# A change to a kernel

A Trainium2 kernel in raw Bass. Each change is traced through the code before it is run; then its result is given, and at the end why.

## The inputs

From the reference program:

~~~python
kernel_name = 'mk_cond_seq_d2_seqx_r8_49dce4'
~~~

The reference program's inputs, by name, type and shape:

~~~text
x: float32 [32, 32, 128]
cond_2048: float32 [32, 256]
mask_BxS_ik0: int32 [32, 32]
L0_cond_ln_g: float32 [128]
L0_cond_ln_b: float32 [128]
L0_cond_ada_w: float32 [384, 256]
L0_cond_ada_b: float32 [384]
L0_cond_in_proj_w: float32 [512, 128]
L0_cond_conv_w: float32 [256, 4]
L0_cond_conv_b: float32 [256]
L0_cond_x_proj_w: float32 [96, 256]
L0_cond_dt_proj_w: float32 [256, 64]
L0_cond_dt_proj_b: float32 [256]
L0_cond_A_log: float32 [256, 16]
L0_cond_D_param: float32 [256]
L0_cond_out_proj_w: float32 [128, 256]
L1_cond_norm_scale: float32 [128]
L1_cond_norm_bias: float32 [128]
L1_cond_Wq: float32 [128, 128]
L1_cond_bq: float32 [128]
L1_cond_Wk: float32 [128, 128]
L1_cond_bk: float32 [128]
L1_cond_Wv: float32 [128, 128]
L1_cond_bv: float32 [128]
L1_cond_film_emb_W: float32 [256, 256]
L1_cond_film_emb_b: float32 [256]
L1_cond_film_norm_scale: float32 [128]
L1_cond_film_norm_bias: float32 [128]
L1_cond_film_out_W: float32 [128, 128]
L1_cond_film_out_b: float32 [128]
~~~

## The kernel

This version passes the check below. Parts that the changes do not touch are left out, as marked.

~~~python
import concourse.bass as bass
from concourse import mybir
from contextlib import ExitStack
B, S, D = 32, 32, 128
DI, N, R, CONV = 256, 16, 64, 4
HEAD = 8
E = 256
EPS = 1e-5
P = 128
HALVES = DI // P
CHUNKS = 2
CB_ = B // CHUNKS
CT = CB_ * S
TILES = CT // P
TB = P // S
KC = E // P
PARTS = 3
BCR = 2 * N
MASKED = -1e30
# ... lines 20 to 31 left out
def mamba_attention_kernel(nc, x, pack_ada, pack_ssm, pack_att, rows, key_rows, mask_row, mask_tok, film_ob, out):
    fp32, bf16, i32 = mybir.dt.float32, mybir.dt.bfloat16, mybir.dt.int32
    ALU, ACT, AX = mybir.AluOpType, mybir.ActivationFunctionType, mybir.AxisListType
    with ExitStack() as ctx:
        def sb(name, shape, dt=fp32):
            return ctx.enter_context(nc.sbuf_tensor(name, shape, dt))
# ... lines 38 to 50 left out
        key_rhs = sb("key_rhs", [2, B * S])
        mask_row_i = sb("mask_row_i", [1, B * S], i32)
        mask_tok_i = sb("mask_tok_i", [P, CHUNKS * TILES], i32)
# ... lines 54 to 58 left out
        def att(name):
            return att_sb[:, at_att[name][0]:at_att[name][1]]
# ... lines 61 to 74 left out
        film_w = att("film_w").rearrange("p (k e) -> p k e", k=KC)
        heads = att("heads")
        bq_row, bv_row, ones_row = (rows_sb[0:1, i * D:(i + 1) * D] for i in range(3))
        cond_s = sb("cond_s", [P, KC, B])
        adas = sb("adas", [P, 3, B])
        ln_tmp = sb("ln_tmp", [P, B])
        ln_mul = sb("ln_mul", [P, B])
        ln_add = sb("ln_add", [P, B])
        films = sb("films", [P, 2, B])
# ... lines 84 to 90 stand in the diff
        sel = sb("sel", [PARTS * BCR, BCR, P], bf16)
        diag_d = sb("diag_d", [P, HALVES, P])
        valid = sb("valid", [P, CHUNKS * TILES])
        half_neg = sb("half_neg", [P, TILES])
        def per_chunk(name, shape, dt=fp32):
# ... lines 96 to 112 stand in the diff
        g = shared("g", [P, HALVES, CT])
        x1 = shared("x1", [P, TILES, D])
        x1b = shared("x1b", [P, TILES, D])
        x1n = shared("x1n", [P, CT])
        k_max = shared("k_max", [P, CB_])
        k_exp = shared("k_exp", [P, CT])
        k_sum = shared("k_sum", [P, CB_])
        k_den = shared("k_den", [P, CB_])
        k_inv = shared("k_inv", [P, CB_])
        k_soft = shared("k_soft", [P, CT])
        q_max = shared("q_max", [P, TILES * D // HEAD])
        q_exp = shared("q_exp", [P, TILES * D])
        q_sum = shared("q_sum", [P, TILES * D // HEAD])
        q_inv = shared("q_inv", [P, TILES * D // HEAD])
        v_sb = shared("v_sb", [P, TILES, D])
# ... lines 128 to 137 stand in the diff
        state = sb("state", [P, RH, HALVES, CT])
        hc = sb("hc", [P, RC, HALVES, CT])
        y_ps = [pb(f"y_ps{h}", [P, CT]) for h in range(HALVES)]
        c_ps = [pb(f"c_ps{i}", [P, CT]) for i in range(2)]
        b_ps = pb("b_ps", [P, CT])
        w0, w1, w2 = (pb(f"w{i}", [P, CT]) for i in range(3))
# ... lines 144 to 150 stand in the diff
            dtu_ready b_mm b_copied drive_ready decay_ready scan_done c_mm hc_ready y_mm
            g_ready proj_mm gated_ready x1_ready x1b_ready stat1 aggr1 var1 rstd1 hat1 hat1_T x1n_ready
            k_mm k_max_ready k_sub_ready k_exp_ready k_sum_ready k_den_ready k_inv_ready k_soft_ready
            q_mm q_max_ready q_sub_ready q_exp_ready q_sum_ready q_inv_ready v_mm v_ready
            q_T q_cm_ready k_T k_big_ready kv_mm kv_ready y1_mm y1_ready
            stat2 aggr2 var2 rstd2 hat2 hat2_T fm_ready fh_ready fs_ready fo_mm res_ready""".split()
        s = {name: sem(name) for name in names}
        def batches(ap):
            return ap.rearrange("p (b t) -> p b t", t=S)
        def over_steps(ap):
            return ap.unsqueeze(2).broadcast_to([P, CB_, S])
# ... lines 162 to 165 left out
        def mine(c):
            return slice(c * CB_, (c + 1) * CB_)
        def tiled(ap):
            return ap.rearrange("p (t e) -> p t e", e=D)
# ... lines 170 to 184 left out
        def _(gp):
            tt, ts = nc.gpsimd.tensor_tensor, nc.gpsimd.tensor_scalar
            def rstd(k, buf, c):
# ... lines 188 to 191 left out
            def drive_step(i):
                c = i // N
                if i % N == 0:
                    gp.wait_ge(s["dtu_ready"], HALVES * (c + 1))
                gp.wait_ge(s["b_copied"], i + 1)
                if i >= RD:
                    gp.wait_ge(s["scan_done"], i - RD + 1)
                tt(drive[:, i % RD, :, :], dtu[c][:, :, :],
                   b_bc[:, i % RB, :].unsqueeze(1).broadcast_to([P, HALVES, CT]), ALU.mult).then_inc(s["drive_ready"], 1)
            nc.gpsimd.memset(half_neg[:, :], -0.5).then_inc(s["cleared"], 1)
            nc.gpsimd.memset(decay[:, :, :, :].rearrange("p r h (b t) -> p (r h b) t", t=S)[:, :, 0:1], 0.0)\
                .then_inc(s["cleared"], 1)
            nc.gpsimd.memset(key_rhs[:, :], 1.0).then_inc(s["cleared"], 1)
            nc.gpsimd.memset(k_big[:, :, :, :], 0.0).then_inc(s["cleared"], 1)
            rstd(0, ln0, 0)
            gp.wait_ge(ssm_in, 16)
            ts(sel[:, :, :], sel_seed.unsqueeze(2).broadcast_to([PARTS * BCR, BCR, P]), 1.0, 0.0, ALU.mult, ALU.add)\
                .then_inc(s["const_gp"], 1)
            for h in range(HALVES):
                ts(diag_d[:, h, :], ident, d_skip[:, h:h + 1], 0.0, ALU.mult, ALU.add).then_inc(s["const_gp"], 1)
            def late_sums(c):
                gp.wait_ge(s["x1_ready"], c + 1)
# ... lines 214 to 241 stand in the diff
            rstd(2, ln2, 1)
        @block.scalar
        def _(act):
            A = nc.scalar.activation
# ... lines 246 to 248 left out
            A(cond_s[:, :, :].rearrange("p k b -> p (k b)"), cond_in, ACT.Silu).then_inc(s["cond_ready"], 1)
            def conv_start(c):
                for h, bank in enumerate((w1, w2)):
                    act.wait_ge(s["x_mm"], HALVES * c + h + 1)
                    A(u[c][:, h, :], bank[:, :], ACT.Identity, bias=conv_b[:, h:h + 1],
                      scale=conv_w[:, h, CONV - 1:CONV]).then_inc(s["conv_first"], 1)
            def silu_u(c):
                for h in range(HALVES):
                    act.wait_ge(s["conv_tap"], HALVES * (CONV - 1) * c + HALVES * (CONV - 2) + h + 1)
                    A(u[c][:, h, :], u[c][:, h, :], ACT.Silu).then_inc(s["u_ready"], 1)
            def silu_z(c, banks):
                for h, bank in enumerate(banks):
                    act.wait_ge(s["z_mm"], HALVES * c + h + 1)
                    A(z_s[c][:, h, :], bank[:, :], ACT.Silu).then_inc(s["z_ready"], 1)
            def copy_dt_rows(c):
                act.wait_ge(s["dtr_mm"], c + 1)
                A(dt_r[c][:, :], w0[0:R, :], ACT.Copy).then_inc(s["dtr_ready"], 1)
# ... lines 266 to 271 stand in the diff
                    A(sp[c][:, h, :], bank[:, :], ACT.Abs, bias=dt_b[:, h:h + 1]).then_inc(s["sp_abs"], 1)
# ... lines 273 to 278 stand in the diff
                    act.wait_ge(s["sp_exp_ready"], HALVES * c + h + 1)
                    A(sp[c][:, h, :], sp[c][:, h, :], ACT.Ln, bias=1.0).then_inc(s["sp_ready"], 1)
            def decays(i):
                c, n = i // N, i % N
                if n == 0:
                    act.wait_ge(s["dt_ready"], HALVES * (c + 1))
                    act.wait_ge(s["a_ready"], 1)
                    act.wait_ge(s["cleared"], 2)
                if i >= RD:
                    act.wait_ge(s["scan_done"], i - RD + 1)
                for h in range(HALVES):
                    A(batches(decay[:, i % RD, h, :])[:, :, 1:S], batches(dt[c][:, h, :])[:, :, 1:S], ACT.Exp,
                      scale=a_neg[:, h * N + n:h * N + n + 1]).then_inc(s["decay_ready"], 1)
            def copy_b(i):
                act.wait_ge(s["b_mm"], i + 1)
                if i >= RB:
                    act.wait_ge(s["drive_ready"], i - RB + 1)
                A(b_bc[:, i % RB, :], b_ps[:, :], ACT.Copy).then_inc(s["b_copied"], 1)
            def x1_affine(c):
# ... lines 298 to 300 left out
                A(x1n[c][:, :], w1[:, :], ACT.Identity, bias=att("norm_b"), scale=att("norm_s"))\
                    .then_inc(s["x1n_ready"], 1)
            def values(c):
                act.wait_ge(s["v_mm"], c + 1)
# ... lines 305 to 313 stand in the diff
                act.wait_ge(s["q_T"], c + 1)
                A(q_cm[c][:, :], w0[:, :], ACT.Copy).then_inc(s["q_cm_ready"], 1)
                act.wait_ge(s["k_T"], c + 1)
                act.wait_ge(s["cleared"], 4)
                if c:
                    act.wait_ge(s["kv_mm"], TILES * c)
                for j in range(TB):
                    A(k_big[j * S:(j + 1) * S, :, j, :], tiled(w2[j * S:(j + 1) * S, :]), ACT.Copy)\
                        .then_inc(s["k_big_ready"], 1)
            def film_silu(c):
                act.wait_ge(s["fh_ready"], c + 1)
# ... lines 325 to 376 stand in the diff
                for t in range(TILES):
                    V.bn_aggr(buf["mv"][c][:, t, :], buf["stats"][c][:, t, :]).then_inc(s[f"aggr{k}"], 1)
                dve.wait_ge(s[f"aggr{k}"], TILES * (c + 1))
                V.tensor_scalar(buf["var"][c][:, :], buf["mv"][c][:, :, 1:2].rearrange("p t o -> p (t o)"), EPS, None,
                                ALU.add).then_inc(s[f"var{k}"], 1)
            def normalise(k, buf, c, src):
                dve.wait_ge(s[f"rstd{k}"], c + 1)
                for t in range(TILES):
                    V.tensor_scalar(buf["hat"][c][:, t, :], src(t), buf["mv"][c][:, t, 0:1], buf["rstd"][c][:, t:t + 1],
                                    ALU.subtract, ALU.mult).then_inc(s[f"hat{k}"], 1)
            def x_tile(c):
                return lambda t: x_sb[:, c * TILES + t, :]
            def adaptive(c):
# ... lines 390 to 400 stand in the diff
                        else:
                            dve.wait_ge(s["conv_tap"], HALVES * ((CONV - 1) * c + back - 2) + h + 1)
                        V.scalar_tensor_tensor(
                            out=batches(u[c][:, h, :])[:, :, back:S], in0=batches(bank[:, :])[:, :, 0:S - back],
# ... lines 405 to 414 stand in the diff
                    V.tensor_copy(bc_parts[c][r, :], bc_rest[c][r, :]).then_inc(s["bc_mid"], 1)
                dve.wait_ge(s["bc_mid"], 2 * (c + 1))
                V.tensor_tensor(bc_parts[c][r, :], bc_rest[c][r, :], bc_parts[c][r, :], ALU.subtract)\
                    .then_inc(s["bc_ready"], 1)
            def relu_dt(c):
                for h, bank in enumerate((w1, w2)):
# ... lines 421 to 431 stand in the diff
                    V.tensor_tensor(dtu[c][:, h, :], dt[c][:, h, :], u[c][:, h, :], ALU.mult).then_inc(s["dtu_ready"], 1)
            def scan(i):
                dve.wait_ge(s["decay_ready"], HALVES * (i + 1))
                dve.wait_ge(s["drive_ready"], i + 1)
                if i >= RH:
                    dve.wait_ge(s["hc_ready"], i - RH + 1)
                V.tensor_tensor_scan(state[:, i % RH, :, :].rearrange("p h t -> p (h t)"),
                                     decay[:, i % RD, :, :].rearrange("p h t -> p (h t)"),
                                     drive[:, i % RD, :, :].rearrange("p h t -> p (h t)"),
                                     0.0, ALU.mult, ALU.add).then_inc(s["scan_done"], 1)
# ... lines 442 to 449 left out
            def gate_z(c):
                dve.wait_ge(s["y_mm"], N * (c + 1))
                dve.wait_ge(s["z_ready"], HALVES * (c + 1))
                for h in range(HALVES):
                    V.tensor_tensor(g[c][:, h, :], y_ps[h][:, :], z_s[c][:, h, :], ALU.mult).then_inc(s["g_ready"], 1)
            def residual(c):
                dve.wait_ge(s["proj_mm"], c + 1)
                dve.wait_ge(s["gate_ready"], 2)
                V.tensor_tensor(x1[c][:, :, :], tiled(w0[:, :]), gate_tok[:, c * TILES:(c + 1) * TILES, :], ALU.mult)\
                    .then_inc(s["gated_ready"], 1)
# ... lines 460 to 467 stand in the diff
                dve.wait_ge(s["k_max_ready"], c + 1)
                V.tensor_tensor(batches(k_exp[c][:, :]), batches(w2[:, :]), over_steps(k_max[c][:, :]), ALU.subtract)\
                    .then_inc(s["k_sub_ready"], 1)
            def queries(c):
                dve.wait_ge(s["q_mm"], c + 1)
                V.tensor_reduce(q_max[c][:, :], in_heads(w0[:, :]), op=ALU.max, axis=AX.X).then_inc(s["q_max_ready"], 1)
# ... lines 474 to 476 left out
            def key_sums(c):
                dve.wait_ge(s["k_exp_ready"], c + 1)
                V.tensor_reduce(k_sum[c][:, :], batches(k_exp[c][:, :]), op=ALU.add, axis=AX.X).then_inc(s["k_sum_ready"], 1)
# ... lines 480 to 490 left out
            def head_blocks(c, tiles):
                if c:
                    dve.wait_ge(s["y1_mm"], c)
                for t in tiles:
                    bank = (w1, w2, w0, w1)[t]
                    dve.wait_ge(s["kv_mm"], TILES * c + t + 1)
                    V.tensor_tensor(kv[:, t, :, :], tiled(bank[:, :]), heads.unsqueeze(1).broadcast_to([P, TB, D]),
                                    ALU.mult).then_inc(s["kv_ready"], 1)
            def attended(c):
                dve.wait_ge(s["y1_mm"], c + 1)
# ... lines 501 to 515 stand in the diff
                V.tensor_tensor(res[c][:, :, :], tiled(w1[:, :]), x1b[c][:, :, :], ALU.add).then_inc(s["res_ready"], 1)
            dve.wait_ge(x_in[0], 16)
            norm_stats(0, ln0, 0, x_tile(0))
            normalise(0, ln0, 0, x_tile(0))
            dve.wait_ge(s["ada_mm"], 1)
            V.tensor_tensor(adas[:, :, :], w1[:, 0:3 * B].rearrange("p (m b) -> p m b", b=B),
                            ada("ada_b").unsqueeze(2).broadcast_to([P, 3, B]), ALU.add).then_inc(s["ada_biased"], 1)
            dve.wait_ge(s["ada_biased"], 1)
            V.tensor_scalar(ln_tmp[:, :], adas[:, 1, :], 1.0, ada("ln_b"), ALU.add, ALU.mult).then_inc(s["ln_tmp_ready"], 1)
            V.tensor_scalar(ln_mul[:, :], adas[:, 1, :], 1.0, ada("ln_g"), ALU.add, ALU.mult).then_inc(s["ln_affine"], 1)
            dve.wait_ge(s["ln_tmp_ready"], 1)
            V.tensor_tensor(ln_add[:, :], ln_tmp[:, :], adas[:, 0, :], ALU.add).then_inc(s["ln_affine"], 1)
            dve.wait_ge(s["ln_affine"], 2)
            adaptive(0)
            conv_taps(0)
# ... lines 531 to 543 stand in the diff
                    .then_inc(s["film_affine"], 1)
                V.tensor_scalar(film_tmp[:, :], films[:, 0, :], 1.0, att("fnorm_b"), ALU.add, ALU.mult)\
# ... lines 546 to 559 stand in the diff
                if n > 0:
                    weigh(i - 1)
                if c == 0 and n == 0:
                    dve.wait_ge(x_in[1], 16)
                    norm_stats(0, ln0, 1, x_tile(1))
                if c == 0 and n == 1:
# ... lines 566 to 608 stand in the diff
            key_sums(1)
# ... lines 610 to 615 stand in the diff
        @block.tensor
        def _(pe):
            mm = nc.tensor.matmul
            def turn(bank, src, done):
                for t in range(TILES):
                    last = nc.tensor.transpose(bank[:, t * P:(t + 1) * P], src(t), ident)
                last.then_inc(done, 1)
            def in_proj(c):
                pe.wait_ge(s["hat0"], TILES * (c + 1))
                if c:
                    pe.wait_ge(s["bc_rest_ready"], c)
# ... lines 627 to 637 left out
            def project_dt(c):
# ... lines 639 to 641 left out
                for h in range(HALVES):
                    last = mm(w0[0:R, :], xp_dt[:, h, :], u[c][:, h, :], start=(h == 0), stop=(h == HALVES - 1))
# ... lines 644 to 650 left out
            def project_bc(c):
                for h in range(HALVES):
                    last = mm(w0[0:PARTS * BCR, :], xp_bc[:, h, :], u[c][:, h, :], start=(h == 0), stop=(h == HALVES - 1))
                last.then_inc(s["bc_mm"], 1)
            def spread_b(i):
                c, n = i // N, i % N
                if n == 0:
                    pe.wait_ge(s["bc_ready"], c + 1)
                if i == 0:
                    pe.wait_ge(s["const_gp"], 1)
                if i >= 1:
                    pe.wait_ge(s["b_copied"], i)
                mm(b_ps[:, :], sel[:, n, :], bc_parts[c][:, :], start=True, stop=True).then_inc(s["b_mm"], 1)
# ... lines 664 to 668 left out
            def skip_term(c):
# ... lines 670 to 674 left out
                for h in range(HALVES):
                    mm(y_ps[h][:, :], diag_d[:, h, :], u[c][:, h, :], start=True, stop=False)
            def sum_states(i):
                n = i % N
                pe.wait_ge(s["hc_ready"], i + 1)
                for h in range(HALVES):
                    last = mm(y_ps[h][:, :], ident, hc[:, i % RC, h, :], start=False, stop=(n == N - 1))
                last.then_inc(s["y_mm"], 1)
# ... lines 683 to 689 stand in the diff
                for t in range(TILES):
                    for h in range(HALVES):
                        last = mm(w0[:, t * D:(t + 1) * D], g[c][:, h, t * P:(t + 1) * P], out_w[:, h, :],
                                  start=(h == 0), stop=(h == HALVES - 1))
                last.then_inc(s["proj_mm"], 1)
# ... lines 695 to 724 stand in the diff
                pe.wait_ge(s["v_ready"], TILES * (c + 1))
                pe.wait_ge(s["k_big_ready"], TB * (c + 1))
                pe.wait_ge(s["q_cm_ready"], c + 1)
                for t in tiles:
                    bank = (w1, w2, w0, w1)[t]
                    if t == 3:
                        pe.wait_ge(s["kv_ready"], TILES * c + 1)
                    mm(bank[:, :], v_sb[c][:, t, :], k_big[:, t, :, :].rearrange("p j e -> p (j e)"),
                       start=True, stop=True).then_inc(s["kv_mm"], 1)
            def attend(c):
                for t in range(TILES):
                    pe.wait_ge(s["kv_ready"], TILES * c + max(t + 1, 2))
                    for j in range(TB):
                        last = mm(w2[j * S:(j + 1) * S, t * D:(t + 1) * D],
                                  q_cm[c][:, (t * TB + j) * S:(t * TB + j + 1) * S], kv[:, t, j, :],
                                  start=True, stop=True, tile_position=(0, j * S))
                last.then_inc(s["y1_mm"], 1)
            def turn_y(c):
                pe.wait_ge(s["hat2"], TILES * (c + 1))
                turn(w0, lambda t: ln2["hat"][c][:, t, :], s["hat2_T"])
            def film_out(c):
                pe.wait_ge(s["fs_ready"], c + 1)
                for t in range(TILES):
                    last = mm(w1[:, t * D:(t + 1) * D], fh[c][:, t * P:(t + 1) * P], att("fo_w"), start=True, stop=True)
# ... lines 749 to 765 stand in the diff
                for k in range(KC):
                    last = mm(w1[:, m * B:(m + 1) * B], ada_w[:, k, m * D:(m + 1) * D], cond_s[:, k, :],
                              start=(k == 0), stop=(k == KC - 1))
            last.then_inc(s["ada_mm"], 1)
            pe.wait_ge(ssm_in, 16)
            in_proj(0)
            pe.wait_ge(s["ada_biased"], 1)
# ... lines 773 to 782 stand in the diff
                c, n = i // N, i % N
                if i + 1 < CHUNKS * N:
# ... lines 785 to 790 left out
                    sum_states(i - 1)
                if c == 0 and n == 2:
# ... lines 793 to 835 stand in the diff
            film_out(1)
def kernel(**inputs):
# ... lines 838 to 883 left out
~~~

## The check

Each version is built for the chip and then run in the instruction-level simulator with its race detector on. The run must end, and the outputs must be finite and agree with the reference within bounds. A version can fail by a data race, a semaphore race, a deadlock, NaN or inf, wrong values, a read of memory that it has not written, or a refusal by the build. The simulator fills memory that was never written with NaN and refuses most reads of bytes that still belong to an earlier tile.

## Change 1, to the kernel above

~~~diff
--- before.py
+++ after.py
@@ -84,7 +84,6 @@
         film_tmp = sb("film_tmp", [P, B])
         film_mul = sb("film_mul", [P, B])
         film_add = sb("film_add", [P, B])
-        gate_x = sb("gate_x", [P, B * S])
         gate_tok = sb("gate_tok", [P, CHUNKS * TILES, D])
         a_exp = sb("a_exp", [P, HALVES * N])
         a_neg = sb("a_neg", [P, HALVES * N])
@@ -96,17 +95,17 @@
             return [sb(f"{name}{c}", shape, dt) for c in range(CHUNKS)]
         def shared(name, shape, dt=fp32):
             return [sb(name, shape, dt)] * CHUNKS
-        def norm_buffers(name, per_chunk):
-            return {"stats": per_chunk(name + "_stats", [P, TILES, 6]), "mv": per_chunk(name + "_mv", [P, TILES, 2]),
-                    "var": per_chunk(name + "_var", [P, TILES]), "rstd": per_chunk(name + "_rstd", [P, TILES]),
-                    "hat": per_chunk(name + "_hat", [P, TILES, D])}
-        ln0, ln1, ln2 = norm_buffers("ln0", per_chunk), norm_buffers("ln1", shared), norm_buffers("ln2", shared)
-        xn = per_chunk("xn", [P, CT])
+        def norm_buffers(name):
+            return {"stats": shared(name + "_stats", [P, TILES, 6]), "mv": shared(name + "_mv", [P, TILES, 2]),
+                    "var": shared(name + "_var", [P, TILES]), "rstd": shared(name + "_rstd", [P, TILES]),
+                    "hat": shared(name + "_hat", [P, TILES, D])}
+        ln0, ln1, ln2 = norm_buffers("ln0"), norm_buffers("ln1"), norm_buffers("ln2")
+        xn = shared("xn", [P, CT])
         u = per_chunk("u", [P, HALVES, CT])
         z_s = per_chunk("z_s", [P, HALVES, CT])
         bc_parts = per_chunk("bc_parts", [PARTS * BCR, CT], bf16)
-        bc_rest = per_chunk("bc_rest", [PARTS * BCR, CT])
-        dt_r = per_chunk("dt_r", [R, CT])
+        bc_rest = shared("bc_rest", [PARTS * BCR, CT])
+        dt_r = shared("dt_r", [R, CT])
         sp = shared("sp", [P, HALVES, CT])
         dt = per_chunk("dt", [P, HALVES, CT])
         dtu = per_chunk("dtu", [P, HALVES, CT])
@@ -128,10 +127,12 @@
         q_cm = shared("q_cm", [P, CT])
         k_big = sb("k_big", [P, TILES, TB, D])
         kv = sb("kv", [P, TILES, TB, D])
+        gate_x = kv[:, 0:2, :, :].rearrange("p t j e -> p (t j e)")
         y1 = shared("y1", [P, TILES, D])
         fh = shared("fh", [P, CT])
         res = per_chunk("res", [P, TILES, D])
-        RD, RB, RH, RC = 3, 3, 3, 3
+        RD, RB, RH, RC = 4, 5, 3, 3
+        LEAD = 2
         decay = sb("decay", [P, RD, HALVES, CT])
         b_bc = sb("b_bc", [P, RB, CT])
         drive = sb("drive", [P, RD, HALVES, CT])
@@ -144,7 +145,7 @@
         x_in = [sem(f"x_in{c}") for c in range(CHUNKS)]
         ada_in, ssm_in, att_in, row_in, mask_in, out_done = (
             sem(n) for n in ("ada_in", "ssm_in", "att_in", "row_in", "mask_in", "out_done"))
-        names = """cleared const_gp cond_ready ada_mm ada_biased ln_tmp_ready ln_affine gate_spread gate_mm gate_ready film_mm
+        names = """cleared const_gp cond_ready ada_mm ada_biased ln_tmp_ready ln_affine gate_spread gate_mm gate_ready mask_neg film_mm
             film_biased film_affine a_exp_ready a_ready mask_ready
             stat0 aggr0 var0 rstd0 hat0 hat0_T xg_ready xn_ready x_mm z_mm conv_first conv_tap u_ready z_ready
             bc_mm bc_top bc_rest_ready bc_mid bc_ready dtr_mm dtr_ready dt_mm sp_abs sp_relu sp_exp_ready sp_ready dt_ready
@@ -214,28 +215,51 @@
                 gp.wait_ge(row_in, 48)
                 tt(x1b[c][:, :, :], x1[c][:, :, :], film_ob_bc[:, :].unsqueeze(1).broadcast_to([P, TILES, D]),
                    ALU.add).then_inc(s["x1b_ready"], 1)
+            def adaptive_shift(c):
+                gp.wait_ge(s["xg_ready"], c + 1)
+                gp.wait_ge(s["ln_affine"], 2)
+                tt(batches(xn[c][:, :]), batches(xn[c][:, :]), over_steps(ln_add[:, mine(c)]), ALU.add)\
+                    .then_inc(s["xn_ready"], 1)
+            def film_shift(c):
+                gp.wait_ge(s["fm_ready"], c + 1)
+                gp.wait_ge(s["film_affine"], 3)
+                tt(batches(fh[c][:, :]), batches(fh[c][:, :]), over_steps(film_add[:, mine(c)]), ALU.add)\
+                    .then_inc(s["fh_ready"], 1)
             def soft_keys(c):
                 gp.wait_ge(s["k_inv_ready"], c + 1)
                 tt(batches(k_soft[c][:, :]), batches(k_exp[c][:, :]), over_steps(k_inv[c][:, :]), ALU.mult)\
                     .then_inc(s["k_soft_ready"], 1)
+            gp.wait_ge(s["ada_biased"], 1)
+            ts(gate_x.rearrange("p (b t) -> p b t", t=S), adas[:, 2, :].unsqueeze(2).broadcast_to([P, B, S]), 1.0, 0.0,
+               ALU.mult, ALU.add).then_inc(s["gate_spread"], 1)
             gp.dma_start(rows_sb[:, :], rows).then_inc(row_in, 16)
             gp.dma_start(key_lhs[:, :], key_rows).then_inc(row_in, 16)
             gp.dma_start(film_ob_bc[:, :], film_ob.partition_broadcast(P)).then_inc(row_in, 16)
-            drive_step(0)
+            gp.wait_ge(mask_in, 32)
+            ts(key_rhs[0:1, :], mask_row_i[:, :], 1.0, MASKED, ALU.is_equal, ALU.mult).then_inc(s["mask_ready"], 1)
+            ts(valid[:, :], mask_tok_i[:, :], 1.0, -1.0, ALU.is_equal, ALU.mult).then_inc(s["mask_neg"], 1)
+            gp.wait_ge(s["mask_neg"], 1)
+            ts(valid[:, :], valid[:, :], 1.0, 1.0, ALU.mult, ALU.add).then_inc(s["mask_ready"], 1)
+            for i in range(LEAD):
+                drive_step(i)
             for i in range(CHUNKS * N):
                 c, n = i // N, i % N
-                if i + 1 < CHUNKS * N:
-                    drive_step(i + 1)
+                if i + LEAD < CHUNKS * N:
+                    drive_step(i + LEAD)
                 if c == 0 and n == 0:
                     rstd(0, ln0, 1)
-                if c == 1 and n == 2:
+                if c == 0 and n == 2:
+                    adaptive_shift(1)
+                if c == 1 and n == 3:
                     rstd(1, ln1, 0)
-                if c == 1 and n == 6:
+                if c == 1 and n == 8:
                     soft_keys(0)
-                if c == 1 and n == 8:
+                if c == 1 and n == 9:
                     late_sums(0)
-                if c == 1 and n == 12:
+                if c == 1 and n == 13:
                     rstd(2, ln2, 0)
+                if c == 1 and n == 14:
+                    film_shift(0)
             rstd(1, ln1, 1)
             soft_keys(1)
             late_sums(1)
@@ -266,6 +290,11 @@
             def top_bc(c):
                 act.wait_ge(s["bc_mm"], c + 1)
                 A(bc_parts[c][:, :], w0[0:PARTS * BCR, :], ACT.Copy).then_inc(s["bc_top"], 1)
+            def copy_gates():
+                for c in range(CHUNKS):
+                    act.wait_ge(s["gate_mm"], c + 1)
+                    A(gate_tok[:, c * TILES:(c + 1) * TILES, :], tiled(c_ps[c][:, :]), ACT.Copy)\
+                        .then_inc(s["gate_ready"], 1)
             def softplus(c):
                 for h, bank in enumerate((w1, w2)):
                     act.wait_ge(s["dt_mm"], HALVES * c + h + 1)
@@ -273,6 +302,7 @@
                     if c:
                         A(dt[c][:, h, :], bank[:, :], ACT.Relu, bias=dt_b[:, h:h + 1]).then_inc(s["sp_relu"], 1)
                 act.wait_ge(s["sp_abs"], HALVES * (c + 1))
+            def softplus_end(c):
                 for h in range(HALVES):
                     A(sp[c][:, h, :], sp[c][:, h, :], ACT.Exp, scale=-1.0).then_inc(s["sp_exp_ready"], 1)
                 for h in range(HALVES):
@@ -305,9 +335,10 @@
                 for t in range(TILES):
                     A(v_sb[c][:, t, :], tiled(w1[:, :])[:, t, :], ACT.Copy, scale=valid[:, c * TILES + t:c * TILES + t + 1])\
                         .then_inc(s["v_ready"], 1)
-            def soft_exps(c):
+            def key_exp(c):
                 act.wait_ge(s["k_sub_ready"], c + 1)
                 A(k_exp[c][:, :], k_exp[c][:, :], ACT.Exp).then_inc(s["k_exp_ready"], 1)
+            def query_exp(c):
                 act.wait_ge(s["q_sub_ready"], c + 1)
                 A(q_exp[c][:, :], q_exp[c][:, :], ACT.Exp).then_inc(s["q_exp_ready"], 1)
             def turned(c):
@@ -325,52 +356,63 @@
                 A(fh[c][:, :], fh[c][:, :], ACT.Silu).then_inc(s["fs_ready"], 1)
             conv_start(0)
             silu_z(0, y_ps)
+            copy_gates()
             silu_u(0)
             copy_dt_rows(0)
             nc.scalar.preload_act_table_set("natural_log_exp_and_others")
             A(a_exp[:, :], a_log, ACT.Exp).then_inc(s["a_exp_ready"], 1)
             softplus(0)
+            softplus_end(0)
             top_bc(0)
-            decays(0)
-            copy_b(0)
-            copy_b(1)
+            for i in range(3):
+                copy_b(i)
+                if i < LEAD:
+                    decays(i)
             for i in range(CHUNKS * N):
                 c, n = i // N, i % N
-                if i + 2 < CHUNKS * N:
-                    copy_b(i + 2)
-                if i + 1 < CHUNKS * N:
-                    decays(i + 1)
+                if i + 3 < CHUNKS * N:
+                    copy_b(i + 3)
+                if i + LEAD < CHUNKS * N:
+                    decays(i + LEAD)
                 if c == 0 and n == 3:
                     conv_start(1)
-                if c == 0 and n == 6:
+                if c == 0 and n == 7:
+                    silu_u(1)
                     silu_z(1, (w0, w1))
-                    silu_u(1)
                     nc.scalar.preload_act_table_set("natural_log_exp_and_others")
-                if c == 0 and n == 7:
+                if c == 0 and n == 8:
                     copy_dt_rows(1)
-                if c == 0 and n == 8:
+                if c == 0 and n == 9:
                     softplus(1)
-                if c == 0 and n == 9:
+                if c == 0 and n == 10:
+                    softplus_end(1)
+                if c == 0 and n == 11:
                     top_bc(1)
-                if c == 1 and n == 3:
+                if c == 1 and n == 4:
                     x1_affine(0)
-                if c == 1 and n == 5:
+                if c == 1 and n == 6:
+                    key_exp(0)
+                if c == 1 and n == 7:
+                    query_exp(0)
+                if c == 1 and n == 8:
                     values(0)
-                    soft_exps(0)
-                if c == 1 and n == 7:
+                if c == 1 and n == 9:
                     turned(0)
-                if c == 1 and n == 14:
+                if c == 1 and n == 15:
                     film_silu(0)
                     nc.scalar.preload_act_table_set("natural_log_exp_and_others")
             x1_affine(1)
+            key_exp(1)
+            query_exp(1)
             values(1)
-            soft_exps(1)
             turned(1)
             film_silu(1)
         @block.vector
         def _(dve):
             V = nc.vector
             def norm_stats(k, buf, c, src):
+                if k:
+                    dve.wait_ge(s[("", "x1_ready", "y1_ready")[k]], c + 1)
                 for t in range(TILES):
                     V.bn_stats(buf["stats"][c][:, t, :], src(t)).then_inc(s[f"stat{k}"], 1)
                 dve.wait_ge(s[f"stat{k}"], TILES * (c + 1))
@@ -390,11 +432,12 @@
                 dve.wait_ge(s["hat0_T"], c + 1)
                 V.tensor_tensor(batches(xn[c][:, :]), batches(w0[:, :]), over_steps(ln_mul[:, mine(c)]), ALU.mult)\
                     .then_inc(s["xg_ready"], 1)
-                dve.wait_ge(s["xg_ready"], c + 1)
-                V.tensor_tensor(batches(xn[c][:, :]), batches(xn[c][:, :]), over_steps(ln_add[:, mine(c)]), ALU.add)\
-                    .then_inc(s["xn_ready"], 1)
-            def conv_taps(c):
-                for back in range(1, CONV):
+                if c == 0:
+                    dve.wait_ge(s["xg_ready"], c + 1)
+                    V.tensor_tensor(batches(xn[c][:, :]), batches(xn[c][:, :]), over_steps(ln_add[:, mine(c)]), ALU.add)\
+                        .then_inc(s["xn_ready"], 1)
+            def conv_taps(c, backs=range(1, CONV)):
+                for back in backs:
                     for h, bank in enumerate((w1, w2)):
                         if back == 1:
                             dve.wait_ge(s["conv_first"], HALVES * c + h + 1)
@@ -405,10 +448,11 @@
                             scalar=conv_w[:, h, CONV - 1 - back:CONV - back],
                             in1=batches(u[c][:, h, :])[:, :, back:S], op0=ALU.mult, op1=ALU.add)\
                             .then_inc(s["conv_tap"], 1)
-            def split_bc(c):
+            def rest_bc(c):
                 dve.wait_ge(s["bc_top"], c + 1)
                 V.tensor_tensor(bc_rest[c][:, :], w0[0:PARTS * BCR, :], bc_parts[c][:, :], ALU.subtract)\
                     .then_inc(s["bc_rest_ready"], 1)
+            def split_bc(c):
                 dve.wait_ge(s["bc_rest_ready"], c + 1)
                 for part in range(1, PARTS):
                     r = slice(part * BCR, (part + 1) * BCR)
@@ -421,11 +465,12 @@
                     dve.wait_ge(s["sp_abs"], HALVES * c + h + 1)
                     V.tensor_scalar(dt[c][:, h, :], bank[:, :], dt_b[:, h:h + 1], 0.0, ALU.add, ALU.max)\
                         .then_inc(s["sp_relu"], 1)
-            def steps(c):
+            def steps_dt(c):
                 dve.wait_ge(s["sp_relu"], HALVES * (c + 1))
                 for h in range(HALVES):
                     dve.wait_ge(s["sp_ready"], HALVES * c + h + 1)
                     V.tensor_tensor(dt[c][:, h, :], sp[c][:, h, :], dt[c][:, h, :], ALU.add).then_inc(s["dt_ready"], 1)
+            def steps_dtu(c):
                 dve.wait_ge(s["u_ready"], HALVES * (c + 1))
                 for h in range(HALVES):
                     dve.wait_ge(s["dt_ready"], HALVES * c + h + 1)
@@ -460,8 +505,6 @@
                 dve.wait_ge(s["gated_ready"], c + 1)
                 V.tensor_tensor(x1[c][:, :, :], x1[c][:, :, :], x_sb[:, c * TILES:(c + 1) * TILES, :], ALU.add)\
                     .then_inc(s["x1_ready"], 1)
-                dve.wait_ge(s["x1_ready"], c + 1)
-                norm_stats(1, ln1, c, lambda t: x1[c][:, t, :])
             def keys(c):
                 dve.wait_ge(s["k_mm"], c + 1)
                 V.tensor_reduce(k_max[c][:, :], batches(w2[:, :]), op=ALU.max, axis=AX.X).then_inc(s["k_max_ready"], 1)
@@ -501,15 +544,14 @@
                 dve.wait_ge(s["q_inv_ready"], c + 1)
                 V.tensor_tensor(in_heads(y1[c][:, :, :].rearrange("p t e -> p (t e)")), in_heads(w2[:, :]),
                                 over_head(q_inv[c][:, :]), ALU.mult).then_inc(s["y1_ready"], 1)
-                dve.wait_ge(s["y1_ready"], c + 1)
-                norm_stats(2, ln2, c, lambda t: y1[c][:, t, :])
             def film(c):
                 dve.wait_ge(s["hat2_T"], c + 1)
                 V.tensor_tensor(batches(fh[c][:, :]), batches(w0[:, :]), over_steps(film_mul[:, mine(c)]), ALU.mult)\
                     .then_inc(s["fm_ready"], 1)
-                dve.wait_ge(s["fm_ready"], c + 1)
-                V.tensor_tensor(batches(fh[c][:, :]), batches(fh[c][:, :]), over_steps(film_add[:, mine(c)]), ALU.add)\
-                    .then_inc(s["fh_ready"], 1)
+                if c:
+                    dve.wait_ge(s["fm_ready"], c + 1)
+                    V.tensor_tensor(batches(fh[c][:, :]), batches(fh[c][:, :]), over_steps(film_add[:, mine(c)]), ALU.add)\
+                        .then_inc(s["fh_ready"], 1)
             def finish(c):
                 dve.wait_ge(s["fo_mm"], c + 1)
                 dve.wait_ge(s["x1b_ready"], c + 1)
@@ -531,13 +573,13 @@
             dve.wait_ge(s["a_exp_ready"], 1)
             V.tensor_scalar(a_neg[:, :], a_exp[:, :], -1.0, None, ALU.mult).then_inc(s["a_ready"], 1)
             relu_dt(0)
-            steps(0)
+            steps_dt(0)
+            steps_dtu(0)
+            rest_bc(0)
             split_bc(0)
-            def second_constants():
-                V.tensor_copy(gate_x[:, :].rearrange("p (b t) -> p b t", t=S),
-                              adas[:, 2, :].unsqueeze(2).broadcast_to([P, B, S])).then_inc(s["gate_spread"], 1)
+            def film_constants():
                 dve.wait_ge(s["film_mm"], 1)
-                V.tensor_tensor(films[:, :, :], w0[:, 0:2 * B].rearrange("p (m b) -> p m b", b=B),
+                V.tensor_tensor(films[:, :, :], w1[:, 0:2 * B].rearrange("p (m b) -> p m b", b=B),
                                 att("film_b").unsqueeze(2).broadcast_to([P, 2, B]), ALU.add).then_inc(s["film_biased"], 1)
                 dve.wait_ge(s["film_biased"], 1)
                 V.tensor_scalar(film_mul[:, :], films[:, 0, :], 1.0, att("fnorm_s"), ALU.add, ALU.mult)\
@@ -546,14 +588,6 @@
                     .then_inc(s["film_affine"], 1)
                 dve.wait_ge(s["film_affine"], 2)
                 V.tensor_tensor(film_add[:, :], film_tmp[:, :], films[:, 1, :], ALU.add).then_inc(s["film_affine"], 1)
-                dve.wait_ge(mask_in, 32)
-                dve.wait_ge(s["cleared"], 3)
-                V.tensor_scalar(key_rhs[0:1, :], mask_row_i[:, :], 1.0, MASKED, ALU.is_equal, ALU.mult)\
-                    .then_inc(s["mask_ready"], 1)
-                V.tensor_scalar(valid[:, :], mask_tok_i[:, :], 1.0, None, ALU.not_equal).then_inc(s["mask_ready"], 1)
-            def gates(c, bank):
-                dve.wait_ge(s["gate_mm"], c + 1)
-                V.tensor_copy(gate_tok[:, c * TILES:(c + 1) * TILES, :], tiled(bank[:, :])).then_inc(s["gate_ready"], 1)
             for i in range(CHUNKS * N):
                 c, n = i // N, i % N
                 scan(i)
@@ -566,43 +600,48 @@
                     normalise(0, ln0, 1, x_tile(1))
                 if c == 0 and n == 2:
                     adaptive(1)
-                if c == 0 and n == 4:
-                    conv_taps(1)
-                if c == 0 and n == 10:
+                if c == 0 and 4 <= n < 4 + CONV - 1:
+                    conv_taps(1, (n - 3,))
+                if c == 0 and n == 8:
+                    film_constants()
+                if c == 0 and n == 11:
+                    rest_bc(1)
+                if c == 0 and n == 12:
                     split_bc(1)
-                    steps(1)
-                if c == 0 and n == 12:
-                    second_constants()
+                    steps_dt(1)
                 if c == 0 and n == 13:
-                    gates(0, w1)
-                    gates(1, w2)
+                    steps_dtu(1)
                 if c == 1 and n == 0:
                     weigh(i - 1)
                     gate_z(0)
                 if c == 1 and n == 2:
                     residual(0)
                 if c == 1 and n == 3:
+                    norm_stats(1, ln1, 0, lambda t: x1[0][:, t, :])
+                if c == 1 and n == 4:
                     normalise(1, ln1, 0, lambda t: x1[0][:, t, :])
-                if c == 1 and n == 5:
+                if c == 1 and n == 6:
                     keys(0)
+                if c == 1 and n == 7:
                     queries(0)
-                if c == 1 and n == 6:
                     key_sums(0)
+                if c == 1 and n == 8:
                     query_sums(0)
-                if c == 1 and n == 9:
-                    head_blocks(0, (0, 1, 2))
                 if c == 1 and n == 10:
-                    head_blocks(0, (3,))
-                if c == 1 and n == 12:
+                    head_blocks(0, (0, 1))
+                if c == 1 and n == 11:
+                    head_blocks(0, (2, 3))
+                if c == 1 and n == 13:
                     attended(0)
-                if c == 1 and n == 13:
+                    norm_stats(2, ln2, 0, lambda t: y1[0][:, t, :])
+                if c == 1 and n == 14:
                     normalise(2, ln2, 0, lambda t: y1[0][:, t, :])
-                if c == 1 and n == 14:
                     film(0)
             weigh(CHUNKS * N - 1)
+            gate_z(1)
             finish(0)
-            gate_z(1)
             residual(1)
+            norm_stats(1, ln1, 1, lambda t: x1[1][:, t, :])
             normalise(1, ln1, 1, lambda t: x1[1][:, t, :])
             keys(1)
             queries(1)
@@ -610,6 +649,7 @@
             query_sums(1)
             head_blocks(1, range(TILES))
             attended(1)
+            norm_stats(2, ln2, 1, lambda t: y1[1][:, t, :])
             normalise(2, ln2, 1, lambda t: y1[1][:, t, :])
             film(1)
             finish(1)
@@ -683,7 +723,7 @@
             def out_proj(c):
                 pe.wait_ge(s["g_ready"], HALVES * (c + 1))
                 if c == 0:
-                    pe.wait_ge(s["film_biased"], 1)
+                    pe.wait_ge(s["bc_rest_ready"], CHUNKS)
                     pe.wait_ge(att_in, 16)
                 else:
                     pe.wait_ge(s["fm_ready"], c)
@@ -695,30 +735,33 @@
             def turn_x1(c):
                 pe.wait_ge(s["hat1"], TILES * (c + 1))
                 if c == 0:
-                    pe.wait_ge(s["gate_ready"], 1)
+                    pe.wait_ge(s["film_biased"], 1)
                 else:
                     pe.wait_ge(s["res_ready"], c)
                 turn(w1, lambda t: ln1["hat"][c][:, t, :], s["hat1_T"])
-            def qkv(c):
-                pe.wait_ge(s["x1n_ready"], c + 1)
+            def key_proj(c):
                 pe.wait_ge(row_in, 48)
                 pe.wait_ge(s["mask_ready"], 2)
-                if c == 0:
-                    pe.wait_ge(s["gate_ready"], 2)
-                else:
+                if c:
                     pe.wait_ge(s["y1_ready"], c)
                 mm(w2[:, :], key_lhs[:, :], key_rhs[:, c * CT:(c + 1) * CT], start=True, stop=False)
+                pe.wait_ge(s["x1n_ready"], c + 1)
                 mm(w2[:, :], att("wk"), x1n[c][:, :], start=False, stop=True).then_inc(s["k_mm"], 1)
+            def token_proj(c, bank, bias, weight, done):
+                for t in range(TILES):
+                    o = bank[:, t * D:(t + 1) * D]
+                    mm(o, ones_row, bias, start=True, stop=False)
+                    last = mm(o, x1n[c][:, t * P:(t + 1) * P], att(weight), start=False, stop=True)
+                last.then_inc(done, 1)
+            def query_proj(c):
                 pe.wait_ge(s["gated_ready"], c + 1)
-                for bank, bias, weight, done in ((w0, bq_row, "wq", "q_mm"), (w1, bv_row, "wv", "v_mm")):
-                    for t in range(TILES):
-                        o = bank[:, t * D:(t + 1) * D]
-                        mm(o, ones_row, bias, start=True, stop=False)
-                        last = mm(o, x1n[c][:, t * P:(t + 1) * P], att(weight), start=False, stop=True)
-                    last.then_inc(s[done], 1)
-            def turn_qk(c):
+                token_proj(c, w0, bq_row, "wq", s["q_mm"])
+            def value_proj(c):
+                token_proj(c, w1, bv_row, "wv", s["v_mm"])
+            def turn_q(c):
                 pe.wait_ge(s["q_exp_ready"], c + 1)
                 turn(w0, lambda t: q_exp[c][:, t * P:(t + 1) * P], s["q_T"])
+            def turn_k(c):
                 pe.wait_ge(s["k_soft_ready"], c + 1)
                 turn(w2, lambda t: k_soft[c][:, t * P:(t + 1) * P], s["k_T"])
             def key_values(c, tiles):
@@ -749,17 +792,16 @@
                 last.then_inc(s["fo_mm"], 1)
             def film_factors():
                 pe.wait_ge(att_in, 16)
-                pe.wait_ge(s["bc_rest_ready"], CHUNKS)
+                pe.wait_ge(s["sp_relu"], HALVES * CHUNKS)
                 for m in range(2):
                     for k in range(KC):
-                        last = mm(w0[:, m * B:(m + 1) * B], film_w[:, k, m * D:(m + 1) * D], cond_s[:, k, :],
+                        last = mm(w1[:, m * B:(m + 1) * B], film_w[:, k, m * D:(m + 1) * D], cond_s[:, k, :],
                                   start=(k == 0), stop=(k == KC - 1))
                 last.then_inc(s["film_mm"], 1)
             def turn_gate():
                 pe.wait_ge(s["gate_spread"], 1)
-                pe.wait_ge(s["sp_relu"], HALVES * CHUNKS)
-                for c, bank in enumerate((w1, w2)):
-                    turn(bank, lambda t: gate_x[:, c * CT + t * P:c * CT + (t + 1) * P], s["gate_mm"])
+                for c in range(CHUNKS):
+                    turn(c_ps[c], lambda t: gate_x[:, c * CT + t * P:c * CT + (t + 1) * P], s["gate_mm"])
             pe.wait_ge(ada_in, 16)
             pe.wait_ge(s["cond_ready"], 1)
             for m in range(3):
@@ -773,10 +815,11 @@
             in_proj_x(0)
             in_proj_z(0, 0, y_ps[0])
             in_proj_z(0, 1, y_ps[1])
+            turn_gate()
             project_dt(0)
             dt_proj(0)
             project_bc(0)
-            for i in range(3):
+            for i in range(4):
                 spread_b(i)
             spread_c(0)
             for i in range(CHUNKS * N):
@@ -793,43 +836,51 @@
                     in_proj(1)
                 if c == 0 and n == 3:
                     in_proj_x(1)
+                if c == 0 and n == 4:
                     in_proj_z(1, 0, w0)
-                if c == 0 and n == 5:
+                if c == 0 and n == 7:
                     in_proj_z(1, 1, w1)
-                if c == 0 and n == 7:
                     project_dt(1)
                 if c == 0 and n == 8:
                     dt_proj(1)
+                if c == 0 and n == 10:
+                    project_bc(1)
                 if c == 0 and n == 9:
-                    project_bc(1)
-                if c == 0 and n == 12:
                     film_factors()
-                    turn_gate()
                 if c == 1 and n == 1:
                     out_proj(0)
-                if c == 1 and n == 3:
+                if c == 1 and n == 4:
                     turn_x1(0)
-                if c == 1 and n == 4:
-                    qkv(0)
+                if c == 1 and n == 5:
+                    key_proj(0)
+                if c == 1 and n == 6:
+                    query_proj(0)
                 if c == 1 and n == 7:
-                    turn_qk(0)
+                    value_proj(0)
                 if c == 1 and n == 8:
-                    key_values(0, (0, 1, 2))
+                    turn_q(0)
                 if c == 1 and n == 9:
+                    turn_k(0)
+                    key_values(0, (0, 1))
+                if c == 1 and n == 10:
+                    key_values(0, (2,))
+                if c == 1 and n == 11:
                     key_values(0, (3,))
-                if c == 1 and n == 11:
+                if c == 1 and n == 12:
                     attend(0)
-                if c == 1 and n == 13:
+                if c == 1 and n == 14:
                     turn_y(0)
-                if c == 1 and n == 15:
-                    film_out(0)
-                if i + 3 < CHUNKS * N:
-                    spread_b(i + 3)
+                if i + 4 < CHUNKS * N:
+                    spread_b(i + 4)
             sum_states(CHUNKS * N - 1)
+            film_out(0)
             out_proj(1)
             turn_x1(1)
-            qkv(1)
-            turn_qk(1)
+            key_proj(1)
+            query_proj(1)
+            value_proj(1)
+            turn_q(1)
+            turn_k(1)
             key_values(1, range(TILES))
             attend(1)
             turn_y(1)
~~~

### Trace

1. Hunks in order.
- `gate_x` loses its own tensor.
- `ln0`, `xn`, `bc_rest`, `dt_r` become `shared`.
- `gate_x` becomes a view of `kv[:, 0:2]`; RD goes 3 to 4, RB 3 to 5, and LEAD=2 is new.
- Semaphore `mask_neg` is added.
- GpSimd gains `adaptive_shift`, `film_shift`, the gate spread and the mask work; `drive_step` leads by 2 and the side work is re-timed.
- ScalarE gains `copy_gates` (c_ps to `gate_tok`); softplus and the exps are split; `silu_u(1)` now precedes `silu_z(1)`; `copy_b` leads by 3 and `decays` by 2.
- VectorE: `norm_stats` takes over the x1/y1 waits, `conv_taps` is split by tap, `split_bc` and `steps` are split, film constants read w1 at n == 8, and gates and masks leave.
- TensorE: `film_factors` writes w1 at n == 9, `turn_gate` writes c_ps in the prologue, qkv is split, and `spread_b` leads by 4.

2. Shapes: TILES = 512/128 = 4 and TB = 4, so `kv[:, 0:2]` holds 2·4·128 = 1024 elements, which equals B·S. Could `kv` be overwritten while `turn_gate` still reads it? `head_blocks(0)` waits on `kv_mm`, raised by matmuls issued after `turn_gate`, and TensorE matmuls complete in program order. The alias is ordered.

3. Shared `ln0`: chunk 1's `norm_stats` runs in VectorE trip 0. `hat` was read by the transposes behind `hat0_T` ≥ 1, which `adaptive(0)` waited for. `var` was read by the GpSimd step behind `rstd0`, which `normalise` waited for. Shared `xn`: `adaptive(1)` waits `hat0_T` ≥ 2, raised after the chunk 0 projections on TensorE. Shared `dt_r`: `copy_dt_rows(1)` waits `dtr_mm` ≥ 2, raised after `dt_proj(0)`. `bc_rest` is both written and read by VectorE; ahead of `rest_bc(1)` its `scan(0)` waits for `drive_ready`, which follows `b_copied`, `b_mm` and so `bc_ready` of chunk 0.

4. The mask write lost `dve.wait_ge(s["cleared"], 3)`. Is `memset(key_rhs)` finished before GpSimd's `ts(key_rhs[0:1, :], ...)`? Between them stands `gp.wait_ge(s["ada_biased"], 1)`. VectorE raises that after `normalise(0, ...)` waited `rstd0`, which comes from a GpSimd instruction later than the memset. Each Q7 core takes its instructions in order, so the memset has landed. `valid` is -(m==1), then plus 1 behind `mask_neg`: 0 or 1, as before.

5. c_ps: `turn_gate` writes it and `copy_gates` reads it before `silu_u(0)`. `spread_c(0)` follows `spread_b(0)`, which waits `bc_ready`; that depends on `bc_top`, a ScalarE copy issued after `copy_gates`. ScalarE is strict FIFO, so the bank is free.

6. `silu_u(1)` before `silu_z(1, (w0, w1))`: may `project_dt(1)` overwrite w0 while Silu reads it? Its waits are in left-out lines 639 to 641, so this stays undecided.

7. Rings, first trips: ScalarE does copy_b 0, decays 0, copy_b 1, decays 1, copy_b 2. TensorE's `spread_b(3)` needs `b_copied` 3, which is met. Middle trip i=6: `copy_b(9)` needs `b_mm` 10, from `spread_b(9)` at the end of TensorE trip 5; `decays(8)` needs `scan_done` 5; `drive_step(8)` needs `b_copied` 9 and `scan_done` 5. Boundary: `drive_step(16)` in GpSimd trip 14 needs `dtu_ready` 4, from VectorE trip 13. Last: `copy_b(31)` in ScalarE trip 28 needs `spread_b(31)` at the end of TensorE trip 27. These waits all look backward.

8. Side work is checked for the same property: each trip must need only trips that the other engine can reach. VectorE trip 2 `adaptive(1)` needs `hat0_T` from TensorE trip 2. TensorE trip 2 has `sum_states(1)`, which needs `hc_ready` 2, from `weigh(1)` in VectorE trip 2, ahead of `adaptive`. So equal trip numbers work: `weigh(i - 1)` stands before VectorE's side work, and `sum_states(i - 1)` stands before TensorE's.

9. Film: VectorE runs `if c == 0 and n == 8: film_constants()`, whose first line is `dve.wait_ge(s["film_mm"], 1)`. The only increment is at the end of `film_factors()`, called on TensorE at `if c == 0 and n == 9`. Can TensorE reach that call while VectorE stands in trip 8?

10. By VectorE trip 8, `scan(8)` and `weigh(7)` are issued, so `hc_ready` can reach 8. `weigh(8)` is issued only in VectorE trip 9. TensorE trip 9 meets `sum_states(i - 1)` = `sum_states(8)` before the side work; its first wait is `pe.wait_ge(s["hc_ready"], i + 1)`, here 9. The lines around that call are partly left out, but the printed call precedes the `n == 2` test, and `sum_states` and `scan` count one increment per step. TensorE therefore waits for `weigh(8)`, VectorE waits for `film_mm`, and `film_mm` waits behind TensorE's block.

11. Could something else free it? `film_mm` has no other producer, and `hc_ready` follows `weigh` on VectorE's in-order stream. ScalarE can still run `softplus(1)` in trip 9 (`copy_b(12)` needs `spread_b(12)`, end of TensorE trip 8; `decays(11)` needs `scan_done` 8, already met), so `sp_relu` can reach 4, but TensorE never gets as far as that wait. The version before had both film calls at n == 12, which satisfies the rule of step 8.

12. More pairs: `rest_bc(1)` trip 11 against `project_bc(1)` trip 10; `residual(0)` 2 against `out_proj(0)` 1; `keys(0)` 6 against `key_proj(0)` 5; `queries(0)` 7 against 6; `head_blocks` tiles 0 and 1 in trip 10 against 9, tile 2 in 11 against 10, tile 3 in 11 against 11; `attended(0)` 13 against 12; `film(0)` 14 against `turn_y(0)` 14; `finish(0)` after both loops. None needs a later TensorE trip. Only the film pair is reversed.

13. Ranking: the film cycle is certain on every schedule, and no printed line shows an earlier race; the w0 question of step 6 rests on unseen lines. The forecast is that VectorE in trip 8 and TensorE in trip 9 will wait on each other for ever.

Verdict before the run: it deadlocks (chance of passing: 4 in 100).

### Result

The version deadlocked.

~~~text
DeadlockException: Deadlock detected!
simulate(): machine quiescent with 19 timeline(s) still parked — deadlock:
  Core 0: DVE waits for PE, PE waits for DVE.
  Core 0: DVE is stuck at I-668 (TensorTensor, kernel.py:582): film_mm (Sem119) is 0 and must be >= 1. PE I-1179 (Matmult, kernel.py:798) would add 1, but comes 7 instructions after I-1170, where PE is stuck.
  Core 0: PE is stuck at I-1170 (Matmult, kernel.py:708): hc_ready (Sem159) is 8 and must be >= 9. DVE I-681 (TensorTensor, kernel.py:492) would add 1, but comes 7 instructions after I-668, where DVE is stuck; 23 more instructions would add to it.
  Core 0: SP is stuck at I-58 (DMACopy, kernel.py:183): res_ready (Sem207) is 0 and must be >= 1. DVE I-959 (TensorTensor, kernel.py:558) woul
~~~

## Trying a fix

Step 10 found this: DVE I-668 awaits `film_mm` 1, while PE I-1170 awaits `hc_ready` 9, held at 8. A repair must put `film_constants()` behind `weigh(8)`; moving `film_factors()` earlier would need trip 9's `sp_relu` inside TensorE trip 8. The message is cut at SP.

~~~diff
--- before.py
+++ after.py
@@ -603,5 +603,5 @@
                 if c == 0 and 4 <= n < 4 + CONV - 1:
                     conv_taps(1, (n - 3,))
-                if c == 0 and n == 8:
+                if c == 0 and n == 10:
                     film_constants()
                 if c == 0 and n == 11:
~~~

In trip 10 VectorE has already issued `weigh(8)`, so `sum_states(8)` passes, `sp_relu` reaches 4 from ScalarE trip 9, and `film_factors()` raises `film_mm`. Bank w1 stays safe because `turn_x1(0)` waits for `film_biased`. No buffer or count changes. The remaining risk is a fault in chunk 1's retimed side work or in left-out waits, which the deadlock hid; the printed pairs all look backward. Chance of passing: 87 in 100.

The patched version passed the check.

The run confirms the cure: the build and race detector accept `film_constants()` at n == 10; the patched version was not run on a chip. No wait is added; the film constants give up two trips of their early start, and n == 9 would also satisfy the printed waits. The forecast's "the printed pairs all look backward" is false: `film(0)` in trip 14 needs `turn_y(0)` in TensorE trip 14. Its "must" is too strict: by the printed waits, `film_factors()` could also stand at the end of TensorE trip 8, behind `spread_b(12)`, because ScalarE can then reach `softplus(1)` in its trip 9 without `weigh(8)`; this was not run.

## Why change 1 failed

Side work on VectorE may wait for TensorE's side work of the same trip, where that work's other waits can be met, but not for that of a later trip: `weigh(i - 1)` and `sum_states(i - 1)` stand before the side work, so each TensorE trip needs VectorE to have reached its own. With both film calls at n == 12 the old kernel kept that rule. A chip would likely hang too: the semaphore waits form the cycle, and the Trainium skill's page on debugging hangs lists unsatisfiable semaphore waits as a cause.

The trace in hindsight. The forecast of a deadlock was right, and steps 8 to 10 decided it. Step 11's numbers hold: `copy_b(12)` depends on `spread_b(12)` from TensorE trip 8, and `decays(11)` needs `scan_done` 8.

Step 6 rested on left-out lines. The patched version keeps `silu_u(1)` before `silu_z(1, (w0, w1))`, and the simulator's race detector accepted it, which settles that doubt for the simulator only. Steps 3 and 4 leaned on the unprinted body of `rstd`, and step 10 on the partly unprinted lines around `sum_states(i - 1)`; the message confirms the wait for `hc_ready` 9, but at line 708, the matmul of `spread_c(10)`, which TensorE trip 9 issues ahead of `sum_states(8)`.

To carry over. When side work in software-pipelined loops is moved to other trips, check for each cross-engine wait that the producer can reach its trip using only what the waiting engine has issued before that wait. Here VectorE in trip n has supplied `hc_ready` n before its side work, while TensorE in trip n + 1 needs n + 1 before its own.
